# A change to a kernel

A Trainium2 kernel in raw Bass. Each change is traced through the code before it is run; then its result is given, and at the end why.

## The inputs

From the reference program:

~~~python
kernel_name = 'mk_dlrm_tower_d1_rec_r8_42eb0e'
~~~

The reference program's inputs, by name, type and shape:

~~~text
dense_ctx: float32 [512, 16]
ids: int32 [512, 39]
tbl_0: float32 [125000, 16]
tbl_1: float32 [12500, 16]
tbl_2: float32 [1250, 16]
tbl_3: float32 [1000, 16]
tbl_4: float32 [1250, 16]
tbl_5: float32 [1000, 16]
tbl_6: float32 [125000, 16]
tbl_7: float32 [1250, 16]
tbl_8: float32 [1250, 16]
tbl_9: float32 [125000, 16]
tbl_10: float32 [125000, 16]
tbl_11: float32 [12500, 16]
tbl_12: float32 [1250, 16]
tbl_13: float32 [125000, 16]
tbl_14: float32 [1000, 16]
tbl_15: float32 [125000, 16]
tbl_16: float32 [1250, 16]
tbl_17: float32 [1000, 16]
tbl_18: float32 [1250, 16]
tbl_19: float32 [1250, 16]
tbl_20: float32 [1000, 16]
tbl_21: float32 [1250, 16]
tbl_22: float32 [1000, 16]
tbl_23: float32 [125000, 16]
tbl_24: float32 [125000, 16]
tbl_25: float32 [1250, 16]
tbl_26: float32 [1250, 16]
tbl_27: float32 [125000, 16]
tbl_28: float32 [1000, 16]
tbl_29: float32 [125000, 16]
tbl_30: float32 [1250, 16]
tbl_31: float32 [1000, 16]
tbl_32: float32 [1250, 16]
tbl_33: float32 [1000, 16]
tbl_34: float32 [1250, 16]
tbl_35: float32 [125000, 16]
tbl_36: float32 [125000, 16]
tbl_37: float32 [1250, 16]
tbl_38: float32 [1250, 16]
W_top1: float32 [272, 512]
b_top1: float32 [512]
W_top2: float32 [512, 256]
b_top2: float32 [256]
W_top3: float32 [256, 1]
L0_rec_W0: float32 [1, 1521, 128]
L0_rec_W1: float32 [1, 4992, 128]
~~~

## The kernel

This version passes the check below. Parts that the changes do not touch are left out, as marked.

~~~python
from contextlib import ExitStack
import concourse.bass as bass
from concourse import mybir
F32 = mybir.dt.float32
BF16 = mybir.dt.bfloat16
F16 = mybir.dt.float16
F32R = mybir.dt.float32r
I32 = mybir.dt.int32
U8 = mybir.dt.uint8
ACT = mybir.ActivationFunctionType
ALU = mybir.AluOpType
B, M, D = 512, 39, 16
H = 128
CH = 128
NCH = B // CH
BB = 32
NB = CH // BB
GB = 8
NG = BB // GB
COLS = BB * D
P3 = 3 * M
PAIRS = M * (M + 1) // 2
NT = -(-PAIRS // 128)
FULL = NT - 1
LEFT = PAIRS - 128 * FULL
ROWS = [128] * FULL + [96]
# ... lines 27 to 39 stand in the diff
VOCAB = [125000, 12500, 1250, 1000, 1250, 1000, 125000, 1250, 1250, 125000, 125000, 12500, 1250, 125000, 1000, 125000,
         1250, 1000, 1250, 1250, 1000, 1250, 1000, 125000, 125000, 1250, 1250, 125000, 1000, 125000, 1250, 1000, 1250,
         1000, 1250, 125000, 125000, 1250, 1250]
# ... lines 43 to 48 stand in the diff
        def sb(name, shape, dt=F32):
            return ctx.enter_context(nc.sbuf_tensor(name, shape, dt))
        def bank(name):
            return ctx.enter_context(nc.psum_tensor(name, [128, 512], F32))
        def sem(name):
            return ctx.enter_context(nc.semaphore(name))
        ids_sb = sb("ids_sb", [128, NCH * M], I32)
        pair_w = sb("pair_w", [128, NT, H])
# ... lines 57 to 62 stand in the diff
        wt2 = sb("wt2", [128, M1, F2])
        bt2 = sb("bt2", [128, M2])
        wt3 = sb("wt3", [128, M2])
        dense_sb = sb("dense_sb", [DENSE, B])
        idb = sb("idb", [128, 128], BF16)
# ... lines 68 to 74 stand in the diff
        with ExitStack() as early:
            def sb_early(name, shape, dt=F32):
                return early.enter_context(nc.sbuf_tensor(name, shape, dt))
            wa = sb_early("wa", [128, NT, H])
# ... lines 79 to 81 left out
            ids_h = sb_early("ids_h", [NS, B], F16)
            eye_f = sb_early("eye_f", [NS, NS])
            eye_h = sb_early("eye_h", [NS, NS], F16)
# ... lines 85 to 101 stand in the diff
        y_sb = sb("y_sb", [1, B])
        w1_sb = sb("w1_sb", [128, M, H])
        pair_bank = [bank("pair_bank0"), bank("pair_bank1")]
        turn_bank = bank("turn_bank")
        x1_bank = bank("x1_bank")
        x1_turn_bank = bank("x1_turn_bank")
        g_bank = [bank("g_bank0"), bank("g_bank1")]
        misc_bank = bank("misc_bank")
        h1_banks = ([turn_bank] * M1, [pair_bank[0], pair_bank[1], x1_bank, misc_bank])
        h2_banks = ([turn_bank] * M2, [turn_bank, g_bank[0]])
# ... lines 112 to 117 stand in the diff
        eye_in = sem("eye_in")
# ... lines 119 to 121 left out
        tab_in = [sem(f"tab_in{n}") for n in range(len(SETS))]
        small_ids_ok = sem("small_ids_ok")
        tab_hi = sem("tab_hi")
        tab_low = sem("tab_low")
        onehot_done = sem("onehot_done")
        looked_up = sem("looked_up")
        looked_ok = sem("looked_ok")
        low_ok = sem("low_ok")
# ... lines 130 to 135 stand in the diff
        split_left = sem("split_left")
        split_mid = sem("split_mid")
        split_done = sem("split_done")
        turned = sem("turned")
        x3_a = sem("x3_a")
        x3_b = sem("x3_b")
        pair_sel = sem("pair_sel")
        sq_done = sem("sq_done")
        hi_act = sem("hi_act")
        hi_dve = sem("hi_dve")
        lo_done = sem("lo_done")
        pair_w_sum = sem("pair_w_sum")
        touched = sem("touched")
        pair_w_done = sem("pair_w_done")
        pair_w_split = sem("pair_w_split")
        xs_ones = sem("xs_ones")
        xt_done = sem("xt_done")
        xs_hi_done = sem("xs_hi_done")
# ... lines 154 to 160 stand in the diff
        x1_done = sem("x1_done")
        g_mm = sem("g_mm")
# ... lines 163 to 173 left out
        def wait(eng, s, value):
            if value > 0:
# ... lines 176 to 181 stand in the diff
        def pieces(c):
# ... lines 183 to 192 stand in the diff
        block = ctx.enter_context(nc.Block())
        @block.sync
        def _(sp):
            def spread(k):
                sp.wait_ge(xs_lo_done, k + 1)
# ... lines 198 to 203 left out
            sp.dma_start(ids_i[:, :], small_ids).then_inc(ids_t_in, 16)
            sp.dma_start(eye_f[:, :], ident_f[0:NS, 0:NS]).then_inc(eye_in, 16)
            sp.dma_start(row_id[:, :, :], row_ids).then_inc(row_id_in, 16)
            for n, (f0, w, rows) in enumerate(SETS):
# ... lines 208 to 233 stand in the diff
        @block.gpsimd
# ... lines 235 to 241 stand in the diff
                        in_offset=bass.IndirectOffsetOnAxis(ap=ids_sb[:, c * M + f:c * M + f + 1], axis=0),
                    ).then_inc(gathered[c], 16)
        @block.tensor
        def _(pe):
            def turn(c, half, to):
                pe.wait_ge(split_first_done, pieces(c))
                pe.wait_ge(split_mid, pieces(c))
# ... lines 249 to 260 stand in the diff
                pe.matmul(pair_bank[n % 2][0:ROWS[t], :], sel[:, t, 0:ROWS[t]], block_rows(k),
                          start=True, stop=True).then_inc(pair_sel, 1)
            def turn_x(k):
                wait(pe, xs_lo_done, k)
                pe.wait_ge(x3_b, k // NB + 1)
                for g in range(NG):
# ... lines 267 to 286 stand in the diff
            def contract_d(k, g):
                if g == 0:
                    pe.wait_ge(x1_rounded, k + 1)
                    pe.wait_ge(xblk_done[k % 2], SPREAD * (k // 2 + 1))
                wait(pe, g_dve if g % 2 else g_act, 2 * k + g // 2)
# ... lines 292 to 302 stand in the diff
                    pe.wait_ge(g_dve, 2 * NB * (c + 1))
                    wait(pe, y_kept, c)
                for i in range(i0, i1):
                    mm = pe.matmul(turn_bank[:, 0:CH], w1_sb[:, i, :], g_sb[:, c % 2, i, :], start=(i == 0), stop=(i == M - 1))
                if i1 == M:
                    mm.then_inc(z2_mm, 1)
# ... lines 309 to 315 left out
            def mlp1(c):
                pe.wait_ge(z2_done, c + 1)
                for m in range(M1):
                    for part in range(3):
                        mm = h1_part(c, m, part)
                    mm.then_inc(h1_mm, 1)
# ... lines 322 to 337 left out
            def mlp3(c, last=False):
                if not last:
                    pe.wait_ge(h2_done, M2 * (c + 1))
                for q in range(M2):
                    if last:
                        pe.wait_ge(h2_done, M2 * c + q + 1)
# ... lines 344 to 379 stand in the diff
                               eye_h[:, f:f + 1].to_broadcast([NS, SP]), ids_h[:, 0:CH], start=True, stop=True)
# ... lines 381 to 393 stand in the diff
                for r in range(rows):
                    pe.wait_ge(onehot_done, sum(at[2] for at in SETS[:n]) + r + 1)
                    for f in range(w):
                        mm = pe.matmul(look_bank[n][:, f * 3 * D:(f + 1) * 3 * D], onehot[n][:, r, f, :],
# ... lines 398 to 426 stand in the diff
            mlp3(NCH - 2)
            pe.wait_ge(xs_lo_done, K)
# ... lines 429 to 434 left out
            mlp2(NCH - 1, True)
            mlp3(NCH - 1, True)
        @block.vector
# ... lines 438 to 445 stand in the diff
                x = emb[:, c * M * D + f0 * D:c * M * D + f1 * D]
                dve.tensor_tensor(rest[:, fields], x, upper(x), ALU.subtract).then_inc(split_left, 1)
            def split_lo(c, f0=0, f1=M):
# ... lines 449 to 455 stand in the diff
                dve.wait_ge(small_ids_ok, n + 1)
                for r in range(rows):
# ... lines 458 to 497 stand in the diff
                dve.tensor_tensor(xs[:, k % 2, 1, :, 0:M], x_turned, xs[:, k % 2, 0, :, 0:M],
                                  ALU.subtract).then_inc(xs_lo_done, 1)
# ... lines 500 to 506 stand in the diff
                dve.tensor_copy(g_cols(k, g), g_bank[g % 2][:, 0:GC].rearrange("p (b i) -> p i b", b=GB)).then_inc(g_dve, 1)
            def relu1(c, last=False):
                for m in range(M1):
# ... lines 510 to 538 stand in the diff
                           0.0).then_inc(xblk_zero, 1)
# ... lines 540 to 542 left out
            dve.tensor_scalar(xs[:, :, 0, :, M], xs[:, :, 0, :, M].bitcast(F32), 1.0, None, ALU.add).then_inc(xs_ones, 1)
# ... lines 544 to 577 stand in the diff
            keep_g(K - 1, 3)
            relu1(NCH - 1, True)
        @block.scalar
        def _(act):
            def keep_turned(c):
                act.wait_ge(turned, 2 * c + 2)
                act.activation(x3[:, c % 2, :, D // 2:D, :].rearrange("p g d b -> p d g b"),
# ... lines 585 to 626 stand in the diff
                x_turned = misc_bank[:, 0:NG * MO].rearrange("p (g i) -> p g i", g=NG)[:, :, 0:M]
                act.activation(xs[:, k % 2, 0, :, 0:M], x_turned, ACT.Copy).then_inc(xs_hi_done, 1)
            def keep_g(k, g):
                act.wait_ge(g_mm, NG * k + g + 1)
                act.activation(g_cols(k, g), g_bank[g % 2][:, 0:GC].rearrange("p (b i) -> p i b", b=GB),
                               ACT.Copy).then_inc(g_act, 1)
            def keep_z2(c):
                act.wait_ge(z2_mm, c + 1)
                act.activation(z2[:, :], turn_bank[:, 0:CH], ACT.Copy).then_inc(z2_done, 1)
            def relu2(c, last=False):
                for m in range(M2):
                    act.wait_ge(h2_mm, M2 * c + (m + 1 if last else M2))
                    act.activation(h2[:, m, :], h2_banks[last][m][:, m * CH:(m + 1) * CH], ACT.Relu,
                                   bias=bt2[:, m:m + 1]).then_inc(h2_done, 1)
# ... lines 641 to 674 stand in the diff
                    act.wait_ge(id_spread, bank + 1)
                    cols = slice(bank * 4 * CH, min((bank + 1) * 4, NS) * CH)
                    last = act.activation(small_ids_h[:, cols], id_bank[bank][0:SP, 0:cols.stop - cols.start], ACT.Copy)
                last.then_inc(small_ids_ok, 1)
            def keep_table(n):
                act.wait_ge(tab_in[n], 32)
                f, r = SETS[n][1:]
                act.activation(tab_parts[n][:, :, :, 0, :].rearrange("p f r d -> p (f r) d"),
                               upper(tab[n][:, :, :, :].rearrange("p f r d -> p (f r d)")).rearrange("p (n d) -> p n d", d=D),
# ... lines 684 to 694 stand in the diff
            act.activation(ids_h[:, :], ids_i[:, :], ACT.Copy).then_inc(ids_t_ok, 1)
# ... lines 696 to 700 left out
# ... lines 701 to 727 stand in the diff
            keep_g(K - 1, 2)
            keep_z2(NCH - 1)
# ... lines 730 to 751 left out
    for n, (_, _, rows) in enumerate(SETS):
# ... lines 753 to 756 left out
    at = np.array(ORDER)
# ... lines 758 to 774 left out
    w1 = give("w1", x["L0_rec_W1"][0].reshape(M, H, H)[ORDER].reshape(M * H, H))
    w_top1 = give("w_top1", x["W_top1"][:2 * H])
    w_dense = give("w_dense", x["W_top1"][2 * H:])
    b_top1 = give("b_top1", x["b_top1"].reshape(M1, 128).T)
    w_top2 = give("w_top2", x["W_top2"])
    b_top2 = give("b_top2", x["b_top2"].reshape(M2, 128).T)
    w_top3 = give("w_top3", x["W_top3"].reshape(M2, 128).T)
    dense_t = give("dense_t", x["dense_ctx"].T)
    ident_f = give("ident_f", np.eye(128, dtype=np.float32))
    ident_b = give("ident_b", np.eye(128, dtype=ml_dtypes.bfloat16))
# ... lines 785 to 789 left out
~~~

## The check

Each version is built for the chip and then run in the instruction-level simulator with its race detector on. The run must end, and the outputs must be finite and agree with the reference within bounds. A version can fail by a data race, a semaphore race, a deadlock, NaN or inf, wrong values, a read of memory that it has not written, or a refusal by the build. The simulator fills memory that was never written with NaN and refuses most reads of bytes that still belong to an earlier tile.

## Change 1, to the kernel above

~~~diff
--- before.py
+++ after.py
@@ -27,13 +27,16 @@
 DVE_ROUNDS = (1, 3, 5)
 ACT_TO = [n - sum(m < n for m in DVE_ROUNDS) for n in range(NT + 1)]
 DVE_TO = [n - ACT_TO[n] for n in range(NT + 1)]
-DVE_X1_AT = 2
 LAG = 2
+LAG1 = 4
 MO = M + 1
 GC = MO * GB
 SPREAD = 16 * GB
 K = NCH * NB
+TILES = NT * K
 RING = 4
+RING2 = 8
+HOT = 5
 DENSE, F1, F2 = 16, 512, 256
 M1, M2 = F1 // 128, F2 // 128
 SP = 125
@@ -43,6 +46,7 @@
 ORDER = [f for v in (1250, 1000) for f in range(M) if VOCAB[f] == v] + [f for f in range(M) if VOCAB[f] > 1250]
 SETS = [(0, 8, 10), (8, 8, 10), (16, 9, 8)]
 NS = 25
+LOOKED = (3, 1, 1, 0)
 def build_tower(nc, ids, tables, pair_w_a, pair_w_b, touches, select, w1, w_top1, w_dense, b_top1, w_top2, b_top2, w_top3,
                 dense_t, ident_b, ident_f, small_ids, row_ids, small_tables, y):
     with ExitStack() as ctx:
@@ -57,6 +61,12 @@
         pair_w_hi = sb("pair_w_hi", [128, NT, H], F32R)
         pair_w_lo = sb("pair_w_lo", [128, FULL, H], F32R)
         sel = sb("sel", [P3, NT, 128], BF16)
+        later_ids = sb("later_ids", [SP, NCH - 2, 8, CH], F16)
+        row_id = sb("row_id", [SP, len(SETS), 10])
+        tab_parts0 = sb("tab_parts0", [SP, 8, 10, 3, D], BF16)
+        later_hot = sb("later_hot", [SP, HOT, 8, CH], BF16)
+        later_looked = sb("later_looked", [128, 8, 3, D])
+        later_low = sb("later_low", [128, 8 * D], I32)
         wt1 = sb("wt1", [128, 2, F1])
         wtd = sb("wtd", [DENSE, F1])
         bt1 = sb("bt1", [128, M1])
@@ -68,7 +78,7 @@
         idf = sb("idf", [128, 128])
         emb = sb("emb", [128, NCH * M * D])
         rest = sb("rest", [128, M * D])
-        parts = sb("parts", [128, 3, M, D], BF16)
+        parts = sb("parts", [128, D, 3, M], BF16)
         x3 = sb("x3", [P3, 2, NB * NG, D, GB], BF16)
         xs = sb("xs", [128, 2, 2, NG, MO], F32R)
         xblk = sb("xblk", [128, 2, 2, NG, GB, MO], F32R)
@@ -85,17 +95,16 @@
             small_ids_h = sb_early("small_ids_h", [SP, NS * CH], F16)
             looked = sb_early("looked", [128, NS, 3, D])
             low_word = sb_early("low_word", [128, NS * D], I32)
-            row_id = sb_early("row_id", [SP, len(SETS), 10])
             tab = [sb_early(f"tab{n}", [SP, w, rows, D]) for n, (_, w, rows) in enumerate(SETS)]
-            tab_parts = [sb_early(f"tab_parts{n}", [SP, w, rows, 3, D], BF16) for n, (_, w, rows) in enumerate(SETS)]
+            tab_parts = [tab_parts0] + [sb_early(f"tab_parts{n}", [SP, *SETS[n][1:], 3, D], BF16) for n in (1, 2)]
             onehot = [sb_early(f"onehot{n}", [SP, rows, w, CH], BF16) for n, (_, w, rows) in enumerate(SETS)]
         prod = sb("prod", [128, RING, COLS])
-        prod_hi = sb("prod_hi", [128, 2, NT, COLS], F32R)
-        prod_lo = sb("prod_lo", [128, 2, FULL, COLS], F32R)
+        prod_hi = sb("prod_hi", [128, RING2, COLS], F32R)
+        prod_lo = sb("prod_lo", [128, RING2, COLS], F32R)
         g_sb = sb("g_sb", [128, 2, MO, CH])
         x1h = sb("x1h", [H, COLS])
-        x1_hi = sb("x1_hi", [128, 2, NG * H], F32R)
-        x1_lo = sb("x1_lo", [128, 2, NG * H], F32R)
+        x1_hi = sb("x1_hi", [128, NG * H], F32R)
+        x1_lo = sb("x1_lo", [128, NG * H], F32R)
         z2 = sb("z2", [128, CH])
         h1 = sb("h1", [128, M1, CH])
         h2 = sb("h2", [128, M2, CH])
@@ -112,6 +121,7 @@
         y_bank = (turn_bank, g_bank[1])
         look_bank = [turn_bank, x1_bank, g_bank[1]]
         id_bank = look_bank + [misc_bank, pair_bank[0], pair_bank[1], g_bank[0]]
+        later_id_bank = [misc_bank, pair_bank[0], turn_bank, pair_bank[1]]
         ids_in = sem("ids_in")
         pair_w_in = sem("pair_w_in")
         row_id_in = sem("row_id_in")
@@ -130,6 +140,7 @@
         words_done = sem("words_done")
         small_in = sem("small_in")
         w1_in = sem("w1_in")
+        idf_in = sem("idf_in")
         mlp_in = sem("mlp_in")
         gathered = [sem(f"gathered{c}") for c in range(NCH)]
         split_first_done = sem("split_first_done")
@@ -154,7 +165,11 @@
         xs_lo_done = sem("xs_lo_done")
         xblk_zero = sem("xblk_zero")
         xblk_done = [sem("xblk_done0"), sem("xblk_done1")]
-        x1_mm = sem("x1_mm")
+        l1_done = sem("l1_done")
+        later_spread = sem("later_spread")
+        later_ids_ok = sem("later_ids_ok")
+        later_hot_done = sem("later_hot_done")
+        later_row = sem("later_row")
         x1_kept = sem("x1_kept")
         x1_turned = sem("x1_turned")
         x1_rounded = sem("x1_rounded")
@@ -176,6 +191,8 @@
                 eng.wait_ge(s, value)
         def upper(ap):
             return ap.bitcast(BF16).rearrange("p (n two) -> p n two", two=2)[:, :, 1]
+        def by_d(ap):
+            return ap.rearrange("p (i d) -> p d i", d=D)
         def low_bytes(ap):
             return ap.rearrange("p f r d -> p (f r d)").bitcast(U8).rearrange(
                 "p (n d four) -> p n four d", d=D, four=4)[:, :, 0:2, :]
@@ -183,10 +200,18 @@
             return c + 2
         def id_banks(n):
             return -(-(SETS[n][0] + SETS[n][1]) // 4)
+        def first_gathered(c):
+            return (0, 8, 16, NS)[LOOKED[c]]
+        def lookups(c):
+            return sum(LOOKED[:c + 1])
         def gathers(c):
-            return 16 * (M if c else M - NS)
+            return 16 * (M - first_gathered(c))
         def block_rows(k):
             return x3[:, k // NB % 2, k % NB * NG:(k % NB + 1) * NG, :, :].rearrange("p g d b -> p (g d b)")
+        def hi(n):
+            return prod_hi[0:ROWS[n % NT], n % RING2, :]
+        def lo(n):
+            return prod_lo[:, n % RING2, :] if n % NT < FULL else prod_hi[32:64, n % RING2, :]
         def g_cols(k, g):
             b0 = (k % NB) * BB + g * GB
             return g_sb[:, k // NB % 2, :, b0:b0 + GB]
@@ -208,26 +233,33 @@
                 by_p = small_tables[n].rearrange("f (p r) d -> p f (r d)", p=SP)
                 for at in (slice(0, 112), slice(112, SP)):
                     sp.dma_start(tab[n][at, :, :, :], by_p[at]).then_inc(tab_in[n], 16)
+            sp.dma_start(idb[:, :], ident_b).then_inc(small_in, 16)
+            sp.wait_ge(onehot_done, 14)
             sp.dma_start(wa[:, :, :], pair_w_a).then_inc(pair_w_in, 16)
             sp.dma_start(wb[:, :, :], pair_w_b).then_inc(pair_w_in, 16)
             sp.dma_start(touch[:, :, :], touches).then_inc(pair_w_in, 16)
             sp.dma_start(sel[:, :, :], select).then_inc(small_in, 16)
-            sp.dma_start(idb[:, :], ident_b).then_inc(small_in, 16)
-            sp.dma_start(idf[:, :], ident_f).then_inc(small_in, 16)
-            sp.wait_ge(looked_up, len(SETS))
-            sp.dma_start(w1_sb[:, :, :], w1.rearrange("(i j) h -> j i h", i=M)).then_inc(w1_in, 16)
-            sp.dma_start(wt1[:, :, :], w_top1.rearrange("(k p) n -> p k n", p=128)).then_inc(mlp_in, 16)
-            sp.dma_start(wtd[:, :], w_dense).then_inc(mlp_in, 16)
-            sp.dma_start(bt1[:, :], b_top1).then_inc(mlp_in, 16)
-            sp.dma_start(wt2[:, :, :], w_top2.rearrange("(k p) n -> p k n", p=128)).then_inc(mlp_in, 16)
-            sp.dma_start(bt2[:, :], b_top2).then_inc(mlp_in, 16)
-            sp.dma_start(wt3[:, :], w_top3).then_inc(mlp_in, 16)
-            sp.dma_start(dense_sb[:, :], dense_t).then_inc(mlp_in, 16)
+            sp.wait_ge(gathered[0], gathers(0))
+            sp.dma_start(idf[:, :], ident_f).then_inc(idf_in, 16)
             sp.wait_ge(xs_ones, 1)
             for k in range(K):
                 if k < 2:
                     sp.wait_ge(xblk_zero, 2 + k)
                 spread(k)
+                if k == 0:
+                    sp.wait_ge(touched, 1)
+                    sp.wait_ge(looked_up, len(SETS))
+                    sp.wait_ge(pair_w_sum, 1)
+                    sp.dma_start(w1_sb[:, :, :], w1.rearrange("(i j) h -> j i h", i=M)).then_inc(w1_in, 16)
+                if k == 1:
+                    sp.dma_start(wt1[:, :, :], w_top1.rearrange("(k p) n -> p k n", p=128)).then_inc(mlp_in, 16)
+                    sp.dma_start(wtd[:, :], w_dense).then_inc(mlp_in, 16)
+                    sp.dma_start(bt1[:, :], b_top1).then_inc(mlp_in, 16)
+                if k == 2:
+                    sp.dma_start(wt2[:, :, :], w_top2.rearrange("(k p) n -> p k n", p=128)).then_inc(mlp_in, 16)
+                    sp.dma_start(bt2[:, :], b_top2).then_inc(mlp_in, 16)
+                    sp.dma_start(wt3[:, :], w_top3).then_inc(mlp_in, 16)
+                    sp.dma_start(dense_sb[:, :], dense_t).then_inc(mlp_in, 16)
             sp.wait_ge(y_kept, NCH)
             sp.dma_start(y, y_sb[:, :]).then_inc(y_out, 16)
             sp.wait_ge(y_out, 16)
@@ -235,7 +267,7 @@
         def _(pool):
             pool.wait_ge(ids_in, 16)
             for c in range(NCH):
-                for f in range(0 if c else NS, M):
+                for f in range(first_gathered(c), M):
                     at = (c * M + f) * D
                     pool.indirect_dma_start(
                         out=emb[:, at:at + D], out_offset=None, in_=tables[f],
@@ -249,12 +281,12 @@
                 pe.wait_ge(split_done, pieces(c))
                 out = to[0:P3, :].bitcast(BF16).rearrange("p (d b) -> p d b", b=CH)
                 for d in range(D // 2):
-                    mm = pe.transpose(out[:, d, :], parts[:, :, :, half * D // 2 + d].rearrange("b q i -> b (q i)"),
+                    mm = pe.transpose(out[:, d, :], parts[:, half * D // 2 + d, :, :].rearrange("b q i -> b (q i)"),
                                       idb[:, :])
                 mm.then_inc(turned, 1)
-            def select_pair(k, t):
-                n = NT * k + t
-                if t == 0 and k % NB == 0:
+            def select_pair(n):
+                k, t = divmod(n, NT)
+                if n % (NT * NB) == 0:
                     pe.wait_ge(x3_a, k // NB + 1)
                     pe.wait_ge(x3_b, k // NB + 1)
                 wait(pe, sq_done, n - 1)
@@ -267,20 +299,23 @@
                     mm = pe.matmul(misc_bank[:, g * MO:g * MO + M], block_rows(k)[:, g * H:(g + 1) * H],
                                    sel[:, 0, 0:M], start=True, stop=True)
                 mm.then_inc(xt_done, 1)
-            def layer1(k, t):
-                pe.wait_ge(lo_done, NT * k + t + 1)
+            def layer1(n):
+                k, t = divmod(n, NT)
+                pe.wait_ge(lo_done, n + 1)
                 if t == 0:
                     wait(pe, x1_kept, k)
                 p = slice(0, ROWS[t])
-                mm = pe.matmul(x1_bank[:, :], pair_w_hi[p, t, :], prod_hi[p, k % 2, t, :], start=(t == 0), stop=(t == FULL))
+                mm = pe.matmul(x1_bank[:, :], pair_w_hi[p, t, :], hi(n), start=(t == 0), stop=(t == FULL))
                 if t < FULL:
-                    pe.matmul(x1_bank[:, :], pair_w_hi[p, t, :], prod_lo[p, k % 2, t, :], start=False, stop=False)
-                    pe.matmul(x1_bank[:, :], pair_w_lo[p, t, :], prod_hi[p, k % 2, t, :], start=False, stop=False)
-                else:
-                    mm.then_inc(x1_mm, 1)
+                    pe.matmul(x1_bank[:, :], pair_w_hi[p, t, :], lo(n), start=False, stop=False)
+                    mm = pe.matmul(x1_bank[:, :], pair_w_lo[p, t, :], hi(n), start=False, stop=False)
+                mm.then_inc(l1_done, 1)
             def turn_x1(k):
                 pe.wait_ge(x1_kept, k + 1)
                 wait(pe, x1_done, 2 * k)
+                c, j = divmod(k, NB)
+                if j == 1 and c + 1 < NCH and LOOKED[c + 1]:
+                    pe.wait_ge(looked_ok, lookups(c + 1))
                 for g in range(NG):
                     mm = pe.transpose(x1_turn_bank[:, g * H:(g + 1) * H], x1h[:, g * 128:(g + 1) * 128], idf[:, :])
                 mm.then_inc(x1_turned, 1)
@@ -292,11 +327,18 @@
                 out = g_bank[g % 2][:, 0:GC]
                 units = slice(g * H, (g + 1) * H)
                 b_hi, b_lo = (xblk[:, k % 2, q, g, :, :].rearrange("p b i -> p (b i)") for q in range(2))
-                pe.matmul(out, x1_hi[:, k % 2, units], b_hi, start=True, stop=False)
-                pe.matmul(out, x1_hi[:, k % 2, units], b_lo, start=False, stop=False)
+                pe.matmul(out, x1_hi[:, units], b_hi, start=True, stop=False)
+                pe.matmul(out, x1_hi[:, units], b_lo, start=False, stop=False)
                 if g % (NG // 2) == 0:
                     pe.wait_ge(x1_done, 2 * k + g // (NG // 2) + 1)
-                pe.matmul(out, x1_lo[:, k % 2, units], b_hi, start=False, stop=True).then_inc(g_mm, 1)
+                pe.matmul(out, x1_lo[:, units], b_hi, start=False, stop=True).then_inc(g_mm, 1)
+            def look_up_later(c, r0, r1):
+                for r in range(r0, r1):
+                    pe.wait_ge(later_hot_done, 10 * (c - 1) + r + 1)
+                    for f in range(8):
+                        mm = pe.matmul(x1_turn_bank[:, f * 3 * D:(f + 1) * 3 * D], later_hot[:, r % HOT, f, :],
+                                       tab_parts0[:, f, r, :, :], start=(r == 0 and f == 0), stop=(r == 9 and f == 7))
+                    mm.then_inc(later_row, 1)
             def layer2(c, i0, i1):
                 if i0 == 0:
                     pe.wait_ge(g_act, 2 * NB * (c + 1))
@@ -344,36 +386,46 @@
                     mm = pe.matmul(y_bank[last][0:1, 0:CH], wt3[:, q:q + 1], h2[:, q, :], start=(q == 0),
                                    stop=(q == M2 - 1))
                 mm.then_inc(y_mm, 1)
-            def period(k):
-                c, j = k // NB, k % NB
-                for t in range(NT):
-                    if k < K:
-                        select_pair(k, t)
-                    layer1(k - 1, t)
-                    if t == 0 and k >= 2:
-                        turn_x1(k - 2)
-                    if t >= NT - NG and k >= 2:
-                        contract_d(k - 2, t - (NT - NG))
-                    if j == 2 and c >= 1:
-                        layer2(c - 1, 3 * t, 3 * t + 3)
-                    if j == 3 and c >= 1 and t < 6:
-                        layer2(c - 1, 21 + 3 * t, 24 + 3 * t)
-                    if j == 3 and c + 1 < NCH and t == 2:
-                        wait(pe, xs_lo_done, k)
-                        turn(c + 1, 0, misc_bank)
-                    if j == 3 and c + 1 < NCH and t == 4:
-                        pe.wait_ge(x3_a, c + 2)
-                        turn(c + 1, 1, misc_bank)
-                    if j == 0 and c >= 2 and t == 2:
-                        mlp1(c - 2)
-                    if j == 0 and c >= 2 and t == 6:
-                        mlp2(c - 2)
-                    if j == 1 and c >= 2 and t == 1:
-                        mlp3(c - 2)
-                    if t == 0 and j == 3 and k < K:
-                        turn_x(k)
-                if j != 3 and k < K:
-                    turn_x(k)
+            def step(n):
+                c, j, t = n // (NT * NB), n // NT % NB, n % NT
+                m = n - LAG1
+                k, u = divmod(m, NT)
+                if u == 0 and k >= 2:
+                    contract_d(k - 2, 2)
+                if n < TILES:
+                    select_pair(n)
+                if u == 0 and k >= 2:
+                    contract_d(k - 2, 3)
+                if m >= 0:
+                    layer1(m)
+                if t == 0 and n < TILES:
+                    turn_x(n // NT)
+                if u == 0 and k >= 1:
+                    turn_x1(k - 1)
+                if u >= 5 and k >= 1:
+                    contract_d(k - 1, u - 5)
+                if n >= TILES:
+                    return
+                if j == 1 and t < 3 and c + 1 < NCH and LOOKED[c + 1]:
+                    if t == 0:
+                        wait(pe, x1_done, 2 * NB * c)
+                    look_up_later(c + 1, (0, 4, 7)[t], (4, 7, 10)[t])
+                if j == 2 and c >= 1:
+                    layer2(c - 1, 3 * t, 3 * t + 3)
+                if j == 3 and c >= 1 and t < 6:
+                    layer2(c - 1, 21 + 3 * t, 24 + 3 * t)
+                if j == 3 and c + 1 < NCH and t == 2:
+                    pe.wait_ge(xs_lo_done, n // NT + 1)
+                    turn(c + 1, 0, misc_bank)
+                if j == 3 and c + 1 < NCH and t == 4:
+                    pe.wait_ge(x3_a, c + 2)
+                    turn(c + 1, 1, misc_bank)
+                if j == 0 and c >= 2 and t == 2:
+                    mlp1(c - 2)
+                if j == 0 and c >= 2 and t == 6:
+                    mlp2(c - 2)
+                if j == 1 and c >= 2 and t == 3:
+                    mlp3(c - 2)
             pe.wait_ge(ids_t_ok, 2)
             for f in range(NS):
                 mm = pe.matmul(id_bank[f // 4][0:SP, f % 4 * CH:(f % 4 + 1) * CH],
@@ -381,13 +433,6 @@
                 if f % 4 == 3 or f == NS - 1:
                     mm.then_inc(id_spread, 1)
             for n, (f0, w, rows) in enumerate(SETS):
-                if n == len(SETS) - 1:
-                    pe.wait_ge(pair_w_in, 48)
-                    for w_pair in (wa, wb):
-                        for t in range(NT):
-                            mm = pe.matmul(x1_turn_bank[0:M, 0:H], touch[0:ROWS[t], t, :], w_pair[0:ROWS[t], t, :],
-                                           start=(w_pair is wa and t == 0), stop=(w_pair is wb and t == NT - 1))
-                    mm.then_inc(touched, 1)
                 pe.wait_ge(tab_hi, n + 1)
                 pe.wait_ge(tab_low, n + 1)
                 pe.wait_ge(small_ids_ok, n + 1)
@@ -398,29 +443,41 @@
                                        tab_parts[n][:, f, r, :, :], start=(r == 0 and f == 0),
                                        stop=(r == rows - 1 and f == w - 1))
                 mm.then_inc(looked_up, 1)
-            pe.wait_ge(small_in, 48)
+            pe.wait_ge(small_ids_ok, len(SETS))
+            pe.wait_ge(looked_ok, 1)
+            for e in range(2 * (NCH - 2)):
+                for f in range(4):
+                    mm = pe.matmul(later_id_bank[e][0:SP, f * CH:(f + 1) * CH],
+                                   eye_h[:, e % 2 * 4 + f:e % 2 * 4 + f + 1].to_broadcast([NS, SP]),
+                                   ids_h[:, (e // 2 + 1) * CH:(e // 2 + 2) * CH], start=True, stop=True)
+                mm.then_inc(later_spread, 1)
+            pe.wait_ge(pair_w_in, 48)
+            for w_pair in (wa, wb):
+                for t in range(NT):
+                    mm = pe.matmul(x1_turn_bank[0:M, 0:H], touch[0:ROWS[t], t, :], w_pair[0:ROWS[t], t, :],
+                                   start=(w_pair is wa and t == 0), stop=(w_pair is wb and t == NT - 1))
+            mm.then_inc(touched, 1)
+            pe.wait_ge(small_in, 32)
             pe.wait_ge(looked_ok, len(SETS))
+            pe.wait_ge(later_ids_ok, 2 * (NCH - 2))
             turn(0, 0, turn_bank)
             turn(0, 1, misc_bank)
-            for t in range(NT):
-                select_pair(0, t)
-            turn_x(0)
+            for n in range(LAG1):
+                step(n)
             pe.wait_ge(pair_w_split, 2)
-            for k in range(1, NB):
-                period(k)
+            pe.wait_ge(idf_in, 16)
+            for n in range(LAG1, NB * NT):
+                step(n)
             pe.wait_ge(w1_in, 16)
             pe.wait_ge(mlp_in, 16 * 7)
-            for k in range(NB, K):
-                period(k)
-            turn_x1(K - 2)
-            for t in range(NT):
-                layer1(K - 1, t)
-                if t == 1:
-                    mlp1(NCH - 2)
-                if t in (3, 4):
-                    contract_d(K - 2, t - 3)
-                if t == 5:
-                    mlp2(NCH - 2)
+            for n in range(NB * NT, TILES):
+                step(n)
+            step(TILES)
+            mlp1(NCH - 2)
+            step(TILES + 1)
+            step(TILES + 2)
+            mlp2(NCH - 2)
+            step(TILES + 3)
             contract_d(K - 2, 2)
             contract_d(K - 2, 3)
             turn_x1(K - 1)
@@ -438,8 +495,8 @@
         def _(dve):
             def split_rest(c, f0=0, f1=M):
                 fields = slice(f0 * D, f1 * D)
-                if c == 0:
-                    dve.wait_ge(words_done, len(SETS) - (f1 < M))
+                if LOOKED[c]:
+                    dve.wait_ge(words_done, lookups(c) - (f1 < M))
                 if f1 == M:
                     dve.wait_ge(gathered[c], gathers(c))
                 wait(dve, split_mid, pieces(c - 1) if c else 0)
@@ -449,7 +506,7 @@
                 fields = slice(f0 * D, f1 * D)
                 dve.wait_ge(split_left, pieces(c) - (f1 < M))
                 wait(dve, turned, 2 * c)
-                dve.tensor_tensor(parts[:, 2, f0:f1, :].rearrange("b i d -> b (i d)"), rest[:, fields], upper(rest[:, fields]),
+                dve.tensor_tensor(parts[:, :, 2, f0:f1], by_d(rest[:, fields]), by_d(upper(rest[:, fields])),
                                   ALU.subtract).then_inc(split_done, 1)
             def one_hot(n):
                 f0, w, rows = SETS[n]
@@ -458,40 +515,50 @@
                     dve.tensor_scalar(onehot[n][:, r, :, :].rearrange("p w b -> p (w b)"),
                                       small_ids_h[:, f0 * CH:(f0 + w) * CH], row_id[:, n, r:r + 1], None,
                                       ALU.is_equal).then_inc(onehot_done, 1)
-            def words(n):
+            def words(n, c=0):
                 f0, w, _ = SETS[n]
-                dve.wait_ge(looked_ok, n + 1)
-                low = low_word[:, f0 * D:(f0 + w) * D]
-                dve.scalar_tensor_tensor(low.rearrange("b (f d) -> b f d", d=D), looked[:, f0:f0 + w, 2, :], 256.0,
-                                         looked[:, f0:f0 + w, 1, :], ALU.mult, ALU.add).then_inc(low_ok, 1)
-                dve.wait_ge(low_ok, n + 1)
-                dve.tensor_tensor(emb[:, f0 * D:(f0 + w) * D].bitcast(I32).rearrange("b (f d) -> b f d", d=D),
-                                  looked[:, f0:f0 + w, 0, :].bitcast(I32), low.rearrange("b (f d) -> b f d", d=D),
+                done = lookups(c - 1) + n + 1 if c else n + 1
+                dve.wait_ge(looked_ok, done)
+                low, words_in = (later_low[:, :], later_looked) if c else (low_word[:, f0 * D:(f0 + w) * D],
+                                                                           looked[:, f0:f0 + w, :, :])
+                dve.scalar_tensor_tensor(low.rearrange("b (f d) -> b f d", d=D), words_in[:, :, 2, :], 256.0,
+                                         words_in[:, :, 1, :], ALU.mult, ALU.add).then_inc(low_ok, 1)
+                dve.wait_ge(low_ok, done)
+                at = (c * M + f0) * D
+                dve.tensor_tensor(emb[:, at:at + w * D].bitcast(I32).rearrange("b (f d) -> b f d", d=D),
+                                  words_in[:, :, 0, :].bitcast(I32), low.rearrange("b (f d) -> b f d", d=D),
                                   ALU.bitwise_or).then_inc(words_done, 1)
             def keep_turned(c, to):
                 dve.wait_ge(turned, 2 * c + 1)
                 dve.tensor_copy(x3[:, c % 2, :, 0:D // 2, :].rearrange("p g d b -> p d g b"),
                                 to[0:P3, :].bitcast(BF16).rearrange("p (d g b) -> p d g b", g=NB * NG, b=GB)).then_inc(x3_a, 1)
-            def round_hi(k, t):
-                dve.wait_ge(sq_done, NT * k + t + 1)
-                wait(dve, x1_mm, k - 1)
-                dve.tensor_copy(prod_hi[0:ROWS[t], k % 2, t, :], prod[0:ROWS[t], (NT * k + t) % RING, :]).then_inc(hi_dve, 1)
-            def take_lo(k, t):
+            def later_one_hot(c, r0, r1):
+                wait(dve, later_ids_ok, 2 * c)
+                for r in range(r0, r1):
+                    wait(dve, later_row, 10 * (c - 1) + r + 1 - HOT)
+                    dve.tensor_scalar(later_hot[:, r % HOT, :, :].rearrange("p w b -> p (w b)"),
+                                      later_ids[:, c - 1, :, :].rearrange("p w b -> p (w b)"), row_id[:, 0, r:r + 1], None,
+                                      ALU.is_equal).then_inc(later_hot_done, 1)
+            def round_hi(n):
+                k, t = divmod(n, NT)
+                dve.wait_ge(sq_done, n + 1)
+                wait(dve, l1_done, n + 1 - RING2)
+                dve.tensor_copy(hi(n), prod[0:ROWS[t], n % RING, :]).then_inc(hi_dve, 1)
+            def take_lo(n):
+                k, t = divmod(n, NT)
                 if t in DVE_ROUNDS:
                     dve.wait_ge(hi_dve, len(DVE_ROUNDS) * k + DVE_TO[t + 1])
                 else:
                     dve.wait_ge(hi_act, (NT - len(DVE_ROUNDS)) * k + ACT_TO[t + 1])
-                wait(dve, x1_mm, k - 1)
+                wait(dve, l1_done, n + 1 - RING2)
                 rows = slice(0, 128) if t < FULL else slice(32, 64)
-                dve.tensor_tensor(prod_lo[:, k % 2, t, :] if t < FULL else prod_hi[rows, k % 2, t, :], prod[rows, (NT * k + t) % RING, :],
-                                  prod_hi[rows, k % 2, t, :], ALU.subtract).then_inc(lo_done, 1)
-            def tiles(k, n0, n1):
-                for n in range(n0, n1):
-                    if k < K:
-                        if n - 1 in DVE_ROUNDS:
-                            round_hi(k, n - 1)
-                        if n >= LAG:
-                            take_lo(k, n - LAG)
+                dve.tensor_tensor(lo(n), prod[rows, n % RING, :], prod_hi[rows, n % RING2, :],
+                                  ALU.subtract).then_inc(lo_done, 1)
+            def tile(n):
+                if n < TILES + 1 and (n - 1) % NT in DVE_ROUNDS:
+                    round_hi(n - 1)
+                if LAG <= n < TILES + LAG:
+                    take_lo(n - LAG)
             def take_xs_lo(k):
                 dve.wait_ge(xs_hi_done, k + 1)
                 x_turned = misc_bank[:, 0:NG * MO].rearrange("p (g i) -> p g i", g=NG)[:, :, 0:M]
@@ -500,7 +567,7 @@
             def take_x1_lo(k):
                 dve.wait_ge(x1_rounded, k + 1)
                 for half in (slice(0, NG // 2 * H), slice(NG // 2 * H, NG * H)):
-                    dve.tensor_tensor(x1_lo[:, k % 2, half], x1_turn_bank[:, half], x1_hi[:, k % 2, half],
+                    dve.tensor_tensor(x1_lo[:, half], x1_turn_bank[:, half], x1_hi[:, half],
                                       ALU.subtract).then_inc(x1_done, 1)
             def keep_g(k, g):
                 dve.wait_ge(g_mm, NG * k + g + 1)
@@ -510,29 +577,34 @@
                     dve.wait_ge(h1_mm, M1 * c + (m + 1 if last else M1))
                     dve.tensor_scalar(h1[:, m, :], h1_banks[last][m][:, m * CH:(m + 1) * CH], bt1[:, m:m + 1], 0.0,
                                       ALU.add, ALU.max).then_inc(h1_done, 1)
-            def period(k):
-                c, j = k // NB, k % NB
-                tiles(k, 0, DVE_X1_AT)
-                if k >= 2:
-                    take_x1_lo(k - 2)
-                if j == 3 and c + 1 < NCH:
+            def step(n):
+                c, j, t = n // (NT * NB), n // NT % NB, n % NT
+                k = n // NT
+                splits = j == 3 and c + 1 < NCH
+                looks = c + 1 < NCH and LOOKED[c + 1]
+                if t == 1 and splits:
                     take_xs_lo(k)
                     split_lo(c + 1)
-                tiles(k, DVE_X1_AT, 4)
-                if j == 3 and c + 1 < NCH:
+                tile(n)
+                if t == 2 and not splits:
+                    take_xs_lo(k)
+                if t == 4 and splits:
                     keep_turned(c + 1, misc_bank)
-                tiles(k, 4, 6)
-                if j == 0 and c >= 2:
+                if t == 4 and k >= 2:
+                    keep_g(k - 2, 1)
+                if t == 5 and k >= 2:
+                    keep_g(k - 2, 3)
+                if t == 6 and k >= 1:
+                    take_x1_lo(k - 1)
+                if looks and j == 0 and t >= 2:
+                    later_one_hot(c + 1, t - 2, t - 1)
+                if looks and j == 1 and t < 5:
+                    later_one_hot(c + 1, 5 + t, 6 + t)
+                if looks and j == 1 and t == 6:
+                    words(0, c + 1)
+                if j == 0 and c >= 2 and t == 5:
                     relu1(c - 2)
-                if k >= 2:
-                    keep_g(k - 2, 1)
-                tiles(k, 6, NT + 1)
-                if k >= 2:
-                    keep_g(k - 2, 3)
-                tiles(k, NT + 1, NT + LAG)
-                if j != 3 or c + 1 == NCH:
-                    take_xs_lo(k)
-                if j == 2 and c + 1 < NCH:
+                if j == 2 and t == 6 and c + 1 < NCH:
                     split_rest(c + 1)
             def zero_xblk(parity):
                 dve.memset(xblk[:, parity, :, :, :, :].rearrange("p q g b i -> p (q g b i)").bitcast(F32),
@@ -544,34 +616,35 @@
             dve.wait_ge(row_id_in, 16)
             for n in range(len(SETS)):
                 one_hot(n)
-            dve.wait_ge(pair_w_in, 48)
-            dve.tensor_tensor(pair_w[:, :, :], wa[:, :, :], wb[:, :, :], ALU.add).then_inc(pair_w_sum, 1)
-            dve.wait_ge(pair_w_sum, 1)
-            dve.wait_ge(touched, 1)
-            dve.tensor_tensor(pair_w[0:M, 0, :], pair_w[0:M, 0, :], x1_turn_bank[0:M, 0:H],
-                              ALU.subtract).then_inc(pair_w_done, 1)
             zero_xblk(1)
             words(0)
             words(1)
             split_rest(0, 0, SETS[2][0])
             split_lo(0, 0, SETS[2][0])
+            words(2)
+            dve.wait_ge(pair_w_in, 48)
+            dve.tensor_tensor(pair_w[:, :, :], wa[:, :, :], wb[:, :, :], ALU.add).then_inc(pair_w_sum, 1)
+            split_rest(0, SETS[2][0])
+            split_lo(0, SETS[2][0])
+            dve.wait_ge(pair_w_sum, 1)
+            dve.wait_ge(touched, 1)
+            dve.tensor_tensor(pair_w[0:M, 0, :], pair_w[0:M, 0, :], x1_turn_bank[0:M, 0:H],
+                              ALU.subtract).then_inc(pair_w_done, 1)
+            keep_turned(0, turn_bank)
             dve.wait_ge(pair_w_split, 1)
             dve.scalar_tensor_tensor(pair_w_lo[:, :, :], pair_w[:, 0:FULL, :], 0.5, pair_w_hi[:, 0:FULL, :], ALU.mult,
                                      ALU.subtract)
             dve.scalar_tensor_tensor(pair_w_hi[64:96, FULL, :], pair_w[64:96, FULL, :], 0.5, pair_w_hi[64:96, FULL, :],
                                      ALU.mult, ALU.subtract).then_inc(pair_w_split, 1)
-            words(2)
-            split_rest(0, SETS[2][0])
-            split_lo(0, SETS[2][0])
-            keep_turned(0, turn_bank)
-            for k in range(NB):
-                period(k)
+            for n in range(NB * NT):
+                step(n)
             dve.wait_ge(mlp_in, 16 * 7)
-            for k in range(NB, K):
-                period(k)
-            take_x1_lo(K - 2)
+            for n in range(NB * NT, TILES):
+                step(n)
+            tile(TILES)
+            tile(TILES + 1)
+            keep_g(K - 2, 1)
             relu1(NCH - 2)
-            keep_g(K - 2, 1)
             keep_g(K - 2, 3)
             take_x1_lo(K - 1)
             keep_g(K - 1, 1)
@@ -585,42 +658,41 @@
                                misc_bank[0:P3, :].bitcast(BF16).rearrange("p (d g b) -> p d g b", g=NB * NG, b=GB),
                                ACT.Copy).then_inc(x3_b, 1)
             def split_first(c, f0=0, f1=M):
-                if c == 0:
-                    act.wait_ge(words_done, len(SETS) - (f1 < M))
+                if LOOKED[c]:
+                    act.wait_ge(words_done, lookups(c) - (f1 < M))
                 if f1 == M:
                     act.wait_ge(gathered[c], gathers(c))
                 wait(act, turned, 2 * c)
-                act.activation(parts[:, 0, f0:f1, :].rearrange("b i d -> b (i d)"),
-                               upper(emb[:, c * M * D + f0 * D:c * M * D + f1 * D]), ACT.Copy).then_inc(split_first_done, 1)
+                act.activation(parts[:, :, 0, f0:f1],
+                               by_d(upper(emb[:, c * M * D + f0 * D:c * M * D + f1 * D])), ACT.Copy).then_inc(split_first_done, 1)
             def split_second(c, f0=0, f1=M):
                 act.wait_ge(split_left, pieces(c) - (f1 < M))
                 wait(act, turned, 2 * c)
-                act.activation(parts[:, 1, f0:f1, :].rearrange("b i d -> b (i d)"),
-                               upper(rest[:, f0 * D:f1 * D]), ACT.Copy).then_inc(split_mid, 1)
-            def square(k, t):
-                n = NT * k + t
+                act.activation(parts[:, :, 1, f0:f1],
+                               by_d(upper(rest[:, f0 * D:f1 * D])), ACT.Copy).then_inc(split_mid, 1)
+            def square(n):
+                t = n % NT
                 act.wait_ge(pair_sel, n + 1)
                 wait(act, lo_done, n + 1 - RING)
                 act.activation(prod[0:ROWS[t], n % RING, :], pair_bank[n % 2][0:ROWS[t], :], ACT.Square).then_inc(sq_done, 1)
-            def round_hi(k, t):
-                act.wait_ge(sq_done, NT * k + t + 1)
-                wait(act, x1_mm, k - 1)
-                act.activation(prod_hi[0:ROWS[t], k % 2, t, :], prod[0:ROWS[t], (NT * k + t) % RING, :], ACT.Copy).then_inc(hi_act, 1)
-            def tiles(k, n0, n1):
-                for n in range(n0, n1):
-                    if k < K:
-                        if n < NT:
-                            square(k, n)
-                        if n >= 1 and n - 1 not in DVE_ROUNDS:
-                            round_hi(k, n - 1)
+            def round_hi(n):
+                act.wait_ge(sq_done, n + 1)
+                wait(act, l1_done, n + 1 - RING2)
+                act.activation(hi(n), prod[0:ROWS[n % NT], n % RING, :], ACT.Copy).then_inc(hi_act, 1)
+            def tile(n):
+                if n < TILES:
+                    square(n)
+                if n >= 1 and (n - 1) % NT not in DVE_ROUNDS:
+                    round_hi(n - 1)
             def keep_x1h(k):
-                act.wait_ge(x1_mm, k + 1)
+                act.wait_ge(l1_done, NT * (k + 1))
                 wait(act, x1_turned, k)
                 act.activation(x1h[:, :], x1_bank[:, :], ACT.Copy).then_inc(x1_kept, 1)
             def keep_x1(k):
                 act.wait_ge(x1_turned, k + 1)
-                wait(act, g_mm, NG * (k - 1))
-                act.activation(x1_hi[:, k % 2, :], x1_turn_bank[:, :], ACT.Copy).then_inc(x1_rounded, 1)
+                wait(act, g_mm, NG * k)
+                wait(act, x1_done, 2 * k)
+                act.activation(x1_hi[:, :], x1_turn_bank[:, :], ACT.Copy).then_inc(x1_rounded, 1)
             def round_xs(k):
                 act.wait_ge(xt_done, k + 1)
                 wait(act, xblk_done[k % 2], SPREAD * (k // 2))
@@ -641,34 +713,35 @@
             def keep_y(c, last=False):
                 act.wait_ge(y_mm, c + 1)
                 act.activation(y_sb[:, c * CH:(c + 1) * CH], y_bank[last][0:1, 0:CH], ACT.Copy).then_inc(y_kept, 1)
-            def period(k):
-                c, j = k // NB, k % NB
-                tiles(k, 0, 1)
-                if k >= 2:
-                    keep_x1(k - 2)
-                if j == 3 and c + 1 < NCH:
+            def step(n):
+                c, j, t = n // (NT * NB), n // NT % NB, n % NT
+                k = n // NT
+                splits = j == 3 and c + 1 < NCH
+                looks = c + 1 < NCH and LOOKED[c + 1]
+                if t == 0 and j == 0 and c >= 2:
+                    keep_z2(c - 2)
+                tile(n)
+                if t == 0:
                     round_xs(k)
-                    split_second(c + 1)
-                if j == 0 and c >= 2:
-                    keep_z2(c - 2)
-                if j == 1 and c >= 2:
+                    if splits:
+                        split_second(c + 1)
+                if t == 3 and k >= 1:
+                    keep_x1h(k - 1)
+                if t == 3 and k >= 2:
+                    keep_g(k - 2, 0)
+                if t == 3 and looks and j == 1:
+                    keep_looked_up(0, c + 1)
+                if t == 4 and k >= 2:
+                    keep_g(k - 2, 2)
+                if t == 5 and k >= 1:
+                    keep_x1(k - 1)
+                if t == 5 and splits:
+                    keep_turned(c + 1)
+                if t == 1 and j == 1 and c >= 2:
                     relu2(c - 2)
-                tiles(k, 1, 4)
-                if k >= 2:
-                    keep_g(k - 2, 0)
-                if j == 1 and c >= 2:
+                if t == 4 and j == 1 and c >= 2:
                     keep_y(c - 2)
-                tiles(k, 4, 6)
-                if j == 3 and c + 1 < NCH:
-                    keep_turned(c + 1)
-                if k >= 2:
-                    keep_g(k - 2, 2)
-                tiles(k, 6, 7)
-                keep_x1h(k - 1)
-                tiles(k, 7, NT + 1)
-                if j != 3 or c + 1 == NCH:
-                    round_xs(k)
-                if j == 2 and c + 1 < NCH:
+                if j == 2 and t == 6 and c + 1 < NCH:
                     split_first(c + 1)
             def keep_ids(n):
                 for bank in range(id_banks(n - 1) if n else 0, id_banks(n)):
@@ -684,11 +757,20 @@
                                ACT.Copy).then_inc(tab_hi, 1)
                 act.activation(tab_parts[n][:, :, :, 1:3, :].rearrange("p f r q d -> p (f r) q d"),
                                low_bytes(tab[n][:, :, :, :]), ACT.Copy).then_inc(tab_low, 1)
-            def keep_looked_up(n):
+            def keep_looked_up(n, c=0):
                 f0, w, _ = SETS[n]
-                act.wait_ge(looked_up, n + 1)
-                act.activation(looked[:, f0:f0 + w, :, :].rearrange("b f q d -> b (f q d)"),
-                               look_bank[n][:, 0:w * 3 * D], ACT.Copy).then_inc(looked_ok, 1)
+                if c:
+                    act.wait_ge(later_row, 10 * c)
+                else:
+                    act.wait_ge(looked_up, n + 1)
+                out = later_looked[:, :, :, :] if c else looked[:, f0:f0 + w, :, :]
+                act.activation(out.rearrange("b f q d -> b (f q d)"),
+                               (x1_turn_bank if c else look_bank[n])[:, 0:w * 3 * D], ACT.Copy).then_inc(looked_ok, 1)
+            def keep_later_ids():
+                for e in range(2 * (NCH - 2)):
+                    act.wait_ge(later_spread, e + 1)
+                    act.activation(later_ids[:, e // 2, e % 2 * 4:e % 2 * 4 + 4, :].rearrange("p w b -> p (w b)"),
+                                   later_id_bank[e][0:SP, :], ACT.Copy).then_inc(later_ids_ok, 1)
             act.wait_ge(eye_in, 16)
             act.activation(eye_h[:, :], eye_f[:, :], ACT.Copy).then_inc(ids_t_ok, 1)
             act.wait_ge(ids_t_in, 16)
@@ -701,27 +783,26 @@
             keep_looked_up(0)
             keep_table(2)
             keep_looked_up(1)
-            act.wait_ge(pair_w_done, 1)
-            act.activation(pair_w_hi[:, :, :], pair_w[:, :, :], ACT.Copy, scale=0.5).then_inc(pair_w_split, 1)
             split_first(0, 0, SETS[2][0])
             split_second(0, 0, SETS[2][0])
             keep_looked_up(2)
+            keep_later_ids()
             split_first(0, SETS[2][0])
             split_second(0, SETS[2][0])
+            act.wait_ge(pair_w_done, 1)
+            act.activation(pair_w_hi[:, :, :], pair_w[:, :, :], ACT.Copy, scale=0.5).then_inc(pair_w_split, 1)
             keep_turned(0)
-            tiles(0, 0, NT + 1)
-            round_xs(0)
-            for k in range(1, NB):
-                period(k)
+            for n in range(NB * NT):
+                step(n)
             act.wait_ge(mlp_in, 16 * 7)
-            for k in range(NB, K):
-                period(k)
-            keep_x1(K - 2)
+            for n in range(NB * NT, TILES):
+                step(n)
+            tile(TILES)
             keep_z2(NCH - 2)
+            keep_x1h(K - 1)
             keep_g(K - 2, 0)
+            keep_g(K - 2, 2)
             relu2(NCH - 2)
-            keep_x1h(K - 1)
-            keep_g(K - 2, 2)
             keep_x1(K - 1)
             keep_y(NCH - 2)
             keep_g(K - 1, 0)
~~~

### Trace

1. Hunks in order.
   - Constants: `DVE_X1_AT` goes. `LAG1 = 4`, `TILES = NT * K`, `RING2 = 8`, `HOT = 5`, `LOOKED = (3, 1, 1, 0)` come.
   - Buffers: `later_ids`, `later_hot`, `later_looked`, `later_low` are new. `row_id` and `tab_parts0` leave the early stack. `parts` is re-laid as [128, D, 3, M]. `prod_hi` and `prod_lo` become rings of 8. `x1_hi` and `x1_lo` become single.
   - Semaphores: `x1_mm` becomes `l1_done`. `idf_in`, `later_spread`, `later_ids_ok`, `later_hot_done`, `later_row` come.
   - SP: the loads are reordered and gated.
   - Pool: fewer gathers for chunks 1 and 2.
   - PE: `period(k)` becomes `step(n)`, plus `look_up_later` into `x1_turn_bank`.
   - DVE: `step(n)`, `later_one_hot`, `words(n, c)`.
   - ACT: `step(n)`, `keep_later_ids`, `keep_looked_up(n, c)`.

2. Numbers. PAIRS = 39*40/2 = 780, so NT = 7, FULL = 6, LEFT = 12. NB = 4, K = 16, TILES = 112, NG = 4. In each `step(n)`, t = n % 7, j = n // 7 % 4 and c = n // 28.

3. Memory of the early stack. Does the moved `w1_sb` load overwrite live early bytes? SP now waits for `touched` 1, `looked_up` 3 and `pair_w_sum` 1 before it. These cover PE's reads of `wa`/`wb`, PE's table reads and DVE's sum. The early words on DVE are finished before `pair_w_sum`, since `words(2)` precedes that sum and its second instruction needs its own `low_ok`. Completion of its last `words_done` is also needed by `split_rest`, which the chain to `spread(0)` includes. This load is covered.

4. Banks in the prologue. Is `later_id_bank[2] = turn_bank` free when PE writes it? `look_bank[0]` is `turn_bank`, and `pe.wait_ge(looked_ok, 1)` stands before the spread. `misc_bank` and the pair banks carried ids, covered by `pe.wait_ge(small_ids_ok, len(SETS))`. The later `turn(0, 0, turn_bank)` is preceded by `later_ids_ok` 4. These close. DVE's read of `touched` data in `x1_turn_bank` precedes `pair_w_done`, then `pair_w_split` 2, which PE waits for before n = 4.

5. Prologue order. PE's `touch` matmuls wait `pair_w_in` 48, whose loads wait only `onehot_done` 14 and the preceding SP loads. DVE reaches `pair_w_in` after `words(2)`, which needs the third `looked_up`; PE issues that before its own wait. ACT's `keep_later_ids` needs `later_spread`, issued after `looked_ok` 1. There is no cycle. `idf` waits for gathers alone, and `idf_in` is waited on before `step(4)`.

6. Ordinary tiles, first trips. PE n = 4 issues `select_pair(4)` needing `sq_done` 3, then `layer1(0)` needing `lo_done` 1. DVE `tile(2)` runs `take_lo(0)` after ACT `tile(1)` has run `round_hi(0)`. ACT `square(4)` needs `lo_done` 1. These advance. Ring of 8: `round_hi(8)` waits `l1_done` 1, which `layer1(0)` gives at PE step 4. That wait is met.

7. The single `x1_hi`: does `keep_x1(k)` overwrite it early? It waits `g_mm >= NG * k` and `x1_done >= 2 * k`, so all four contractions and both subtractions of k-1 are over. Step 7k+4 runs contraction pieces 2 and 3 of k-2; their bank waits are `keep_g(k-2, 0)` on ACT at t = 3 and `keep_g(k-2, 1)` on DVE at t = 4. Neither needs a later PE step.

8. The later one-hots, which DVE runs for c = 0 because `LOOKED[1]` is 1:
   - `if looks and j == 0 and t >= 2: later_one_hot(c + 1, t - 2, t - 1)` gives rows 0 to 4 at n = 2..6.
   - `if looks and j == 1 and t < 5: later_one_hot(c + 1, 5 + t, 6 + t)` gives rows 5 to 9 at n = 7..11.
   
   Both stand after `tile(n)` in DVE's order. PE runs rows 0–3 at n = 7, 4–6 at n = 8 and 7–9 at n = 9, from `(0, 4, 7)[t], (4, 7, 10)[t]`. So PE asks at step 9 for a row that DVE makes at step 11. Does DVE's path there need a PE step after 9?

9. PE n = 7: row 3 needs `later_hot_done` 4, produced at DVE n = 5. DVE `tile(5)` only does `take_lo(3)`, fed by `round_hi(3)` at n = 4. This passes. PE n = 8: row 6 needs count 7, produced at DVE n = 8, where `tile(8)` does `take_lo(6)` only; ACT gave `round_hi(6)` in `tile(7)`. The ring wait `later_row >= 2` is met by PE's step 7. This passes too.

10. PE n = 9: `select_pair(9)` and `layer1(5)` issue, bringing `pair_sel` to 10. Rows 7, 8 and 9 then wait for counts 8, 9 and 10.
    - Count 8: DVE n = 9, `tile(9)` does `round_hi(8)` needing `sq_done` 9, available, and `take_lo(7)`. Then comes row 7, whose ring wait `later_row >= 3` is met.
    - Count 9: DVE n = 10, `tile(10)` has (10-1) % 7 = 2, so it does no rounding; `take_lo(8)` uses the finished DVE round. Row 8 follows.
    - Count 10: DVE n = 11, `tile(11)` has (11-1) % 7 = 3, in `DVE_ROUNDS`. So `round_hi(10)` comes first with `dve.wait_ge(sq_done, n + 1)`, i.e. 11. The eleventh increment is `square(10)` on ACT, which has `act.wait_ge(pair_sel, n + 1)`, i.e. 11. The eleventh `pair_sel` is `select_pair(10)`, the first part of PE `step(10)`.
    
    PE is still in `step(9)` at `pe.wait_ge(later_hot_done, 10)`. The Trainium skill says each engine has its own instruction stream and that matmuls start in program order, so `select_pair(10)` cannot pass that wait.

11. Can another instruction break the cycle? `later_hot_done` rises only in `later_one_hot`, called nowhere but in DVE's `step`; `pair_sel` only in `select_pair`; `sq_done` only in `square`. The cycle is PE (row 9) → DVE (`round_hi(10)`) → ACT (`square(10)`) → PE (`select_pair(10)`). It does not depend on timing.

12. A further place. `look_up_later` fills `x1_turn_bank` at n = 7..9 and ACT reads it in `keep_looked_up(0, 1)` at n = 10. The next writer is `turn_x1(0)` at PE n = 11, since m = 7, u = 0. Its guard is `if j == 1 and c + 1 < NCH and LOOKED[c + 1]`, and divmod(0, 4) gives j = 0, so no `looked_ok` wait. `x1_kept` 1 comes from `keep_x1h(0)`, issued just before `keep_looked_up`; `lo_done` 8 and `sq_done` 10 are earlier still. PE's overwrite is thus unordered against ACT's read, but it lies at step 11, beyond the wait of step 10.

13. Ranking. The unordered overwrite of `x1_turn_bank` is real on paper but unreachable. The wait of PE on one-hot row 9 is certain on every schedule and is met at n = 9 of the first chunk. The forecast is a deadlock among PE, DVE and ACT.

Verdict before the run: it deadlocks (chance of passing: 3 in 100).

### Result

The version deadlocked.

~~~text
DeadlockException: Deadlock detected!
simulate(): machine quiescent with 27 timeline(s) still parked — deadlock:
  core 0 I-1087: parked on SemWait { wait: SyncWait { sync_type: semaphore, id: 152, ant_name: Some("later_hot_done"), wait_mode: sem_ge_imm, wait_value: Some(10), wait_reg: None }, receive_overhead_ns: 29 }
  core 0 I-2773: parked on SemWait { wait: SyncWait { sync_type: semaphore, id: 134, ant_name: Some("sq_done"), wait_mode: sem_ge_imm, wait_value: Some(11), wait_reg: None }, receive_overhead_ns: 11 }
  core 0 I-3550: parked on SemWait { wait: SyncWait { sync_type: semaphore, id: 133, ant_name: Some("pair_sel"), wait_mode: sem_ge_imm, wait_value: Some(11), wait_reg: None }, receive_overhead_ns: 4 }
  core 0 I-4324: parked on SemWait { wait: SyncWait { sync_type: semaphore, id: 96, ant_name: Some("barrier_Pool_Activation_PE_DVE_SP_gather"), wait_mode: sem_ge_imm, wait_value: Some(4), wait_reg: None }, receive_overhead_ns: 8 }
[cut]
~~~

## Trying a fix

Step 10 found it: I-1087 is PE wanting `later_hot_done` 10, I-2773 DVE wanting `sq_done` 11, I-3550 ACT wanting `pair_sel` 11. Mended too: step 12's guard, and the tail, where `keep_g(K - 2, 1)` precedes the `relu1(NCH - 2)` that PE's `mlp2` likely awaits.

~~~diff
--- before.py
+++ after.py
@@ -315,5 +315,5 @@
                 wait(pe, x1_done, 2 * k)
                 c, j = divmod(k, NB)
-                if j == 1 and c + 1 < NCH and LOOKED[c + 1]:
+                if j == 0 and c + 1 < NCH and LOOKED[c + 1]:
                     pe.wait_ge(looked_ok, lookups(c + 1))
                 for g in range(NG):
@@ -599,6 +599,6 @@
                 if looks and j == 0 and t >= 2:
                     later_one_hot(c + 1, t - 2, t - 1)
-                if looks and j == 1 and t < 5:
-                    later_one_hot(c + 1, 5 + t, 6 + t)
+                if looks and j == 1 and t < 3:
+                    later_one_hot(c + 1, 5 + 2 * t, min(7 + 2 * t, 10))
                 if looks and j == 1 and t == 6:
                     words(0, c + 1)
@@ -644,6 +644,6 @@
             tile(TILES)
             tile(TILES + 1)
+            relu1(NCH - 2)
             keep_g(K - 2, 1)
-            relu1(NCH - 2)
             keep_g(K - 2, 3)
             take_x1_lo(K - 1)
~~~

DVE now makes rows 5 and 6 at n = 7, 7 and 8 at n = 8, and 9 at n = 9, before `round_hi(10)`; their ring waits need at most PE's previous or current step. `turn_x1(4 * c)` waits for a copy that ACT issues one step earlier. At the tail `relu1` needs only `mlp1`, issued before `contract_d(14, 1)`. Left-out waits and a further hidden fault in later chunks remain the risk. Chance of passing: 77 in 100.

The patched version passed the check.

The run confirms the patched version under the simulator; it was not run on a chip. The patch cures the cycle: row 9 now precedes `tile(11)`. The `j == 0` guard and the tail swap were not tested alone, and the swap rests on a guess at the left-out lines of `mlp2`. The one-hots give up their even spacing over five steps. By the printed code, calling the `j == 1` one-hots before `tile(n)` would break this cycle too (not run).

## Why change 1 failed

The rule is the code's: each queue obeys its waits in program order, and the Trainium skill gives each engine its own stream. Before the change the one-hots were all made in the prologue, ahead of the pair tiles, and `relu1(NCH - 2)` stood ahead of `keep_g(K - 2, 1)`. A chip would hang too (not run).

The trace in hindsight. The forecast was right, by the real cause. Step 10 decided it. One false remark, harmless: step 5's "`idf` waits for gathers alone"; `sp.wait_ge(onehot_done, 14)` stands earlier on the same queue.

Step 12's second fault is sound on paper: `turn_x1(0)` has j = 0, so the `j == 1` guard skips `looked_ok`. The failing run stopped before PE's step 11, so no run showed it. The patched version does not have it: with `j == 0`, `turn_x1(0)` waits `looked_ok` 4.

The trace did not look at the tail, where DVE's `keep_g(K - 2, 1)` needs `contract_d(K - 2, 1)` from PE's `step(TILES + 3)`, behind `mlp2(NCH - 2)`. That this closes a second cycle rests on the left-out waits of `mlp2`, and no run reached it unpatched.

Step 11's claim about who increments rested partly on left-out lines; the message fits it.

To carry over. When a producer's rows are spread over pipeline steps, compare the step in which the consuming engine waits for the last row with the step that makes it. Then check whether the producer's earlier instructions on that queue need work the consumer issues after its wait.
